# Retimed lag schedule for the epilogue of the second adjacency sweep, with a separate lag for the square root

A Trainium2 kernel in raw Bass, reviewed for correctness before it was run.

## The reference

~~~python
import numpy as np
import jax
import jax.numpy as jnp
def _softmax(x, axis=-1):
    return jax.nn.softmax(x, axis=axis)
def _gelu(x):
    return jax.nn.gelu(x, approximate=True)
def _silu(x):
    return jax.nn.silu(x)
def _sigmoid(x):
    return jax.nn.sigmoid(x)
def _layernorm(x, axis=-1, eps=1e-05):
    m = jnp.mean(x, axis=axis, keepdims=True)
    v = jnp.var(x, axis=axis, keepdims=True)
    return (x - m) / jnp.sqrt(v + eps)
def _scatter_add(tgt, idx, src, axis=0):
    return tgt.at[idx].add(src)
def _segment_sum(src, seg, n):
    return jax.ops.segment_sum(src, seg, n)
kernel_name = 'mk_adj_resnorm_d2_adj_r2_2e016f'
def setup_inputs(seed: int=0):
    np.random.seed(seed)
    _w = jnp.asarray
    def _rec_inputs():
        import jax
        import jax.numpy as jnp
        _gk = jax.random.key(seed)
        x = -0.0005207 + 1.001 * jax.random.normal(jax.random.fold_in(_gk, 1), (4096, 128), jnp.float32)
        _w = (1.0 + jnp.arange(4096, dtype=jnp.float32)) ** (-0.5)
        _w = _w / _w.mean()
        _pij = jnp.clip(0.00195312 * _w[:, None] * _w[None, :], 0.0, 1.0)
        _a = jax.random.uniform(jax.random.fold_in(_gk, 2), (4096, 4096)) < _pij
        _a = jnp.logical_or(_a, jnp.eye(4096, dtype=bool))
        _af = _a.astype(jnp.float32)
        _af = _af * jax.random.uniform(jax.random.fold_in(_gk, 3), (4096, 4096), jnp.float32, 0.05, 1)
        adj = _af
        return (x, adj)
    x, adj = _rec_inputs()
    def _L0_gnn_setup():
        import jax, jax.numpy as jnp
        import numpy as np
        N = 4096
        D = 128
        L = 3
        def _cxin_conv(x, a, eps, W, b):
            ax = a @ x
            h = ax + (1.0 + eps[0]) * ax
            for i in range(L):
                h = jax.nn.relu(h @ W[i].T + b[i])
            return h
        key = jax.random.key(seed)
        ks = jax.random.split(key, 8)
        s = 1.0 / np.sqrt(D)
        return {'x1': jax.random.normal(ks[0], (N, D), jnp.float32), 'x2': jax.random.normal(ks[1], (N, D), jnp.float32), 'G1': jax.random.uniform(ks[2], (N, N), jnp.float32), 'G2': jax.random.uniform(ks[3], (N, N), jnp.float32), 'eps1': jnp.zeros((1,), jnp.float32), 'eps2': jnp.zeros((1,), jnp.float32), 'W1': jax.random.normal(ks[4], (L, D, D), jnp.float32) * s, 'b1': jnp.zeros((L, D), jnp.float32), 'W2': jax.random.normal(ks[5], (L, D, D), jnp.float32) * s, 'b2': jnp.zeros((L, D), jnp.float32), 'Wm': jax.random.normal(ks[6], (D, 2 * D), jnp.float32) * (1.0 / np.sqrt(2 * D)), 'bm': jnp.zeros((D,), jnp.float32)}
    _L0_gnn_all = _L0_gnn_setup()
    _L0_gnn_in = {k: v for k, v in _L0_gnn_all.items() if k in ('x2', 'eps1', 'eps2', 'W1', 'b1', 'W2', 'b2', 'Wm', 'bm')}
    del _L0_gnn_all
    def _L1_gnn_setup():
        import jax, jax.numpy as jnp
        import numpy as np
        N = 4096
        F_IN = 128
        F_OUT = 128
        key = jax.random.key(seed)
        k1, k2, k3 = jax.random.split(key, 3)
        H = jax.random.normal(k1, (N, F_IN), dtype=jnp.float32)
        A_tilde = jax.random.uniform(k2, (N, N), dtype=jnp.float32)
        limit = np.sqrt(6.0 / (F_IN + F_OUT)).astype(np.float32)
        W = jax.random.uniform(k3, (F_IN, F_OUT), dtype=jnp.float32, minval=-limit, maxval=limit)
        return {'H': H, 'A_tilde': A_tilde, 'W': W}
    _L1_gnn_all = _L1_gnn_setup()
    _L1_gnn_in = {k: v for k, v in _L1_gnn_all.items() if k in ('W',)}
    del _L1_gnn_all
    return {'x': x, 'adj': adj, 'L0_gnn_x2': _L0_gnn_in['x2'], 'L0_gnn_eps1': _L0_gnn_in['eps1'], 'L0_gnn_eps2': _L0_gnn_in['eps2'], 'L0_gnn_W1': _L0_gnn_in['W1'], 'L0_gnn_b1': _L0_gnn_in['b1'], 'L0_gnn_W2': _L0_gnn_in['W2'], 'L0_gnn_b2': _L0_gnn_in['b2'], 'L0_gnn_Wm': _L0_gnn_in['Wm'], 'L0_gnn_bm': _L0_gnn_in['bm'], 'L1_gnn_W': _L1_gnn_in['W']}
def reference(x, adj, L0_gnn_x2, L0_gnn_eps1, L0_gnn_eps2, L0_gnn_W1, L0_gnn_b1, L0_gnn_W2, L0_gnn_b2, L0_gnn_Wm, L0_gnn_bm, L1_gnn_W):
    import jax
    import jax.numpy as jnp
    def _L0_gnn_ref(x1, x2, G1, G2, eps1, eps2, W1, b1, W2, b2, Wm, bm):
        import jax, jax.numpy as jnp
        import numpy as np
        N = 4096
        D = 128
        L = 3
        def _cxin_conv(x, a, eps, W, b):
            ax = a @ x
            h = ax + (1.0 + eps[0]) * ax
            for i in range(L):
                h = jax.nn.relu(h @ W[i].T + b[i])
            return h
        out1 = _cxin_conv(x1, G1, eps1, W1, b1)
        out2 = _cxin_conv(x2, G2, eps2, W2, b2)
        merged = jnp.concatenate((out1, out2), axis=1)
        return merged @ Wm.T + bm
    def _L1_gnn_ref(H, A_tilde, W):
        import jax, jax.numpy as jnp
        import numpy as np
        N = 4096
        F_IN = 128
        F_OUT = 128
        d_inv_sqrt = jnp.sum(A_tilde, axis=1) ** (-0.5)
        A_norm = d_inv_sqrt[:, None] * A_tilde * d_inv_sqrt[None, :]
        H_next = A_norm @ H @ W
        return jax.nn.relu(H_next)
    x = _layernorm(x + _L0_gnn_ref(x, L0_gnn_x2, adj, adj, L0_gnn_eps1, L0_gnn_eps2, L0_gnn_W1, L0_gnn_b1, L0_gnn_W2, L0_gnn_b2, L0_gnn_Wm, L0_gnn_bm), axis=-1)
    x = _layernorm(x + _L1_gnn_ref(x, adj, L1_gnn_W), axis=-1)
    return x
_drawn_inputs = setup_inputs
def setup_inputs(seed=0):
    import zlib
    import numpy as np
    out = dict(_drawn_inputs(seed))
    spreads = {'L0_gnn_b1': (0.0, 0.1), 'L0_gnn_b2': (0.0, 0.1), 'L0_gnn_bm': (0.0, 0.1)}
    factors = {}
    for name, (base, spread) in spreads.items():
        noise = np.random.default_rng([zlib.crc32(name.encode()), seed]).standard_normal(out[name].shape)
        drawn = base * np.exp(spread * noise) if base else spread * noise
        out[name] = jnp.asarray(drawn.astype(out[name].dtype))
    for name, factor in factors.items():
        out[name] = (out[name] * factor).astype(out[name].dtype)
    return out
~~~

## The kernel before

This version passed the check below.

~~~python
import concourse.bass as bass
from concourse import mybir
F32 = mybir.dt.float32
F32R = mybir.dt.float32r
ALU = mybir.AluOpType
ACT = mybir.ActivationFunctionType
P = 128
N = 4096
D = 128
BLOCK = 512
NB = N // BLOCK
JT = BLOCK // P
UT = 2
UNIT = UT * BLOCK
UPC = JT // UT
UPB = NB * UPC
LAYERS = 3
LN_EPS = 1e-5
EARLY = 2
ORDER = list(range(NB - 1, NB - 1 - EARLY, -1)) + list(range(NB - EARLY))
POS = {b: k for k, b in enumerate(ORDER)}
HB = NB - EARLY
RAW_SLOTS = 8
SPLIT_SLOTS = 4
SEQ = [0, 7, 1, 6, 2, 5, 3, 4]
SWEEP2 = [(i, [b for b in range(min(i, HB), NB)]) for i in SEQ]
UNITS2 = [(i, b, u) for i, blocks in SWEEP2 for b in blocks for u in range(UPC)]
N1 = NB * UPB
FIRST = [min(m for m, x in enumerate(UNITS2) if x[0] == i) for i in SEQ]
LAST = [max(m for m, x in enumerate(UNITS2) if x[0] == i) for i in SEQ]
AGG_LAG, OUT_LAG, RELU_LAG, ADD_LAG, STATS_LAG, MOMENTS_LAG, ROOT_LAG, RSTD_LAG, NORM_LAG = \
    8, 8, 12, 13, 14, 15, 16, 17, 18
STEPS2 = len(UNITS2) + NORM_LAG + 1
PAIRS = NB // 2
SPLIT2 = [(pair, br) for pair in (3, 0, 1) for br in range(2)] + \
    [(None, s) for s in range(SPLIT_SLOTS)] + [(2, br) for br in range(2)]
SPLIT2_SLOTS = len(SPLIT2)
FREED_BY = [max(POS[2 * pair], POS[2 * pair + 1]) * UPC + UPC - 1 if pair is not None
            else UPB - SPLIT_SLOTS + s for pair, s in SPLIT2]
PRE = 6
PRE_AFTER = {FREED_BY[m] + SPLIT_SLOTS: [q for q in range(PRE) if FREED_BY[q] == FREED_BY[m]]
             for m in range(PRE)}
N7 = (NB - 1) * UPB
TAIL = []
for u in range(UPB):
    TAIL += [("turn", u)] + [("sweep2", m) for m in PRE_AFTER.get(u, [])]
TAIL += [("sweep2", m) for m in range(PRE, len(UNITS2))]
AT_TURN = {u: N7 + k for k, (kind, u) in enumerate(TAIL) if kind == "turn"}
AT_SWEEP2 = {m: N7 + k for k, (kind, m) in enumerate(TAIL) if kind == "sweep2"}
W_LAYER = [[(3 * br + l) * D for l in range(LAYERS)] for br in range(2)]
W_MERGE = [6 * D, 7 * D]
W_GCN = 8 * D
B_LAYER = [[3 * br + l for l in range(LAYERS)] for br in range(2)]
TURNS = (NB - 2) // 2
HID_STEPS = 2 * (LAYERS + 1)
MLP_STEPS = 2 * LAYERS
def build(nc, adj, x1, x2, weights, biases, eps, bm, out):
    from contextlib import ExitStack
    with ExitStack() as ctx:
        def sb(name, shape, dt=F32):
            return ctx.enter_context(nc.sbuf_tensor(name, shape, dt))
        def bank(name):
            return ctx.enter_context(nc.psum_tensor(name, [P, BLOCK], F32))
        def sem(name):
            return ctx.enter_context(nc.semaphore(name))
        x_hi = [sb(f"x{br}_hi", [P, NB * BLOCK], F32R) for br in range(2)]
        x_lo = [sb(f"x{br}_lo", [P, NB * BLOCK], F32R) for br in range(2)]
        hs_hi = sb("hs_hi", [P, NB * BLOCK], F32R)
        hs_lo = sb("hs_lo", [P, NB * BLOCK], F32R)
        res = sb("res", [P, NB * BLOCK])
        part = sb("part", [P, NB * BLOCK])
        raw = sb("raw", [P, RAW_SLOTS * UNIT])
        a_hi = sb("a_hi", [P, SPLIT_SLOTS * UNIT], F32R)
        a_lo = sb("a_lo", [P, SPLIT_SLOTS * UNIT], F32R)
        rowacc = sb("rowacc", [P, UNIT])
        rowsum = sb("rowsum", [P, BLOCK])
        hid = [sb(f"hid{br}", [P, BLOCK]) for br in range(2)]
        wts = sb("wts", [P, 9 * D])
        bias = sb("bias", [P, 6])
        gain = sb("gain", [P, 2])
        bm_all = sb("bm_all", [P, D])
        ones = sb("ones", [P, 1])
        dinv = sb("dinv", [P, NB * JT])
        stats = sb("stats", [P, JT * 6])
        meanvar = sb("meanvar", [P, JT * 2])
        rstd = sb("rstd", [P, JT])
        shift = sb("shift", [P, JT])
        root = sb("root", [P, 3 * JT])
        dcur = sb("dcur", [P, JT])
        sum_bank = [[bank(f"sum{par}{br}") for br in range(2)] for par in range(2)]
        ah_bank = bank("ah")
        mlp_bank = [bank(f"mlp{br}") for br in range(2)]
        mix_bank = bank("mix")
        ah2_bank = [sum_bank[0][0], ah_bank]
        z_bank = [sum_bank[0][1], sum_bank[1][1]]
        s_x = [sem(f"x_loaded{k}") for k in range(NB)]
        s_xh = sem("x_hi_ready")
        s_xp = sem("x_parts_ready")
        s_res = sem("x_plus_bm")
        s_w = sem("weights_loaded")
        s_ones = sem("ones_ready")
        s_gain = sem("gain_ready")
        s_raw = [sem(f"raw_loaded{s}") for s in range(RAW_SLOTS)]
        s_hi = sem("a_hi_ready")
        s_lo = sem("a_lo_ready")
        s_used = sem("split_slots_free")
        s_acc = sem("rowacc_step")
        s_hid = sem("hidden_ready")
        s_mlp = sem("layer_done")
        s_deg = sem("degree_done")
        s_dinv = sem("dinv_ready")
        s_mix = sem("mix_done")
        s_ln = sem("ln_step")
        s_h = sem("h_ready")
        s_part = sem("part_saved")
        s_agg = sem("agg_ready")
        s_z = sem("z_done")
        s_relu = sem("relu_ready")
        s_ln2 = sem("ln2_step")
        s_root = sem("root_step")
        s_tick = sem("vector_tick")
        s_shift = sem("shift_ready")
        s_sqrt = sem("sqrt_done")
        s_fin = sem("result_ready")
        s_out = sem("last_stored")
        s_out_pool = sem("others_stored")
        block = ctx.enter_context(nc.Block())
        LN_STEPS = 6
        LN2_STEPS = 4
        ROOT_STEPS = 4
        def slot(n):
            return raw[:, (n % RAW_SLOTS) * UNIT:(n % RAW_SLOTS + 1) * UNIT]
        def split(s):
            return a_hi, a_lo, slice((s % SPLIT_SLOTS) * UNIT, (s % SPLIT_SLOTS + 1) * UNIT)
        def split2(m):
            pair, s = SPLIT2[m % SPLIT2_SLOTS]
            if pair is None:
                return split(s)
            return x_hi[s], x_lo[s], slice(pair * UNIT, (pair + 1) * UNIT)
        def free2(m):
            if m < SPLIT2_SLOTS:
                return SPLIT_SLOTS + N7 + FREED_BY[m] + 1
            return SPLIT_SLOTS + N1 + m - SPLIT2_SLOTS + 1
        def loads(n):
            return 16 * (n // RAW_SLOTS + 1)
        def cols(t, b, n=1):
            return t[:, b * BLOCK:(b + n) * BLOCK]
        def stage(k):
            return cols(part, k)
        @block.sync
        def _(sp):
            def load_x(k):
                sp.dma_start(cols(res, ORDER[k]), x1[ORDER[k]]).then_inc(s_x[k], 16)
                sp.dma_start(stage(k), x2[ORDER[k]]).then_inc(s_x[k], 16)
            load_x(0)
            for n in range(UPB):
                if n >= RAW_SLOTS:
                    sp.wait_ge(s_lo, n - RAW_SLOTS + 1)
                sp.dma_start(slot(n), adj[n]).then_inc(s_raw[n % RAW_SLOTS], 16)
                if n == 0:
                    load_x(1)
                if n == 4:
                    sp.dma_start(wts[:, :], weights).then_inc(s_w, 16)
                if n % UPC == UPC - 1 and n // UPC + 2 < NB:
                    load_x(n // UPC + 2)
            with sp.Fori(UPB // RAW_SLOTS, N7 // RAW_SLOTS) as turn:
                for s in range(RAW_SLOTS):
                    n = turn * RAW_SLOTS + s
                    sp.wait_ge(s_lo, turn * RAW_SLOTS + (s - RAW_SLOTS + 1))
                    sp.dma_start(slot(s), adj[bass.ds(n, 1)].rearrange("a p f -> p (a f)"))\
                      .then_inc(s_raw[s], 16)
            for n, (kind, k) in enumerate(TAIL, N7):
                if kind == "turn":
                    source = N7 + k
                else:
                    i, b, u = UNITS2[k]
                    source = i * UPB + POS[b] * UPC + u
                sp.wait_ge(s_lo, n - RAW_SLOTS + 1)
                sp.dma_start(slot(n), adj[source]).then_inc(s_raw[n % RAW_SLOTS], 16)
            sp.wait_ge(s_fin, NB)
            sp.dma_start(out[SEQ[-1]], cols(res, SEQ[-1])).then_inc(s_out, 16)
            sp.wait_ge(s_out, 16)
        @block.gpsimd
        def _(pool):
            pool.memset(ones[:, :], 1.0).then_inc(s_ones, 1)
            pool.wait_ge(s_w, 64)
            pool.wait_ge(s_xp, 2 * NB)
            for b in range(NB):
                r = cols(res, b).rearrange("p (t d) -> p t d", d=D)
                pool.tensor_tensor(r, r, bm_all[:, None, :].to_broadcast([P, JT, D]),
                                   ALU.add).then_inc(s_res, 1)
            for q, i in enumerate(SEQ[:-1]):
                pool.wait_ge(s_fin, q + 1)
                pool.dma_start(out[i], cols(res, i)).then_inc(s_out_pool, 16)
            pool.wait_ge(s_out_pool, 16 * (NB - 1))
        @block.scalar
        def _(act):
            act.dma_start(bias[:, :], biases).then_inc(s_w, 16)
            act.dma_start(bm_all[:, :], bm.to_broadcast([P, D])).then_inc(s_w, 16)
            act.dma_start(gain[:, :], eps.to_broadcast([P, 2])).then_inc(s_w, 16)
            def high(s, loaded, free, to):
                hi, _, c = to
                act.wait_ge(s_raw[s % RAW_SLOTS], loaded)
                act.wait_ge(s_used, free)
                nc.scalar.activation(hi[:, c], slot(s), ACT.Copy).then_inc(s_hi, 1)
            def high2(m):
                high(AT_SWEEP2[m], loads(AT_SWEEP2[m]), free2(m), split2(m))
            def sums_out(m, par):
                act.wait_ge(s_used, (m + 1) * UPB + SPLIT_SLOTS)
                for br in range(2):
                    nc.scalar.activation(hid[br][:, :], sum_bank[par][br][:, :], ACT.Identity,
                                         scale=gain[:, br:br + 1]).then_inc(s_hid, 1)
            def relus(m, l):
                for br in range(2):
                    act.wait_ge(s_mlp, m * MLP_STEPS + (2 * l + br + 1))
                    c = B_LAYER[br][l]
                    nc.scalar.activation(hid[br][:, :], mlp_bank[br][:, :], ACT.Relu,
                                         bias=bias[:, c:c + 1]).then_inc(s_hid, 1)
            def save_part(m):
                nc.scalar.activation(part[:, bass.ds(m * BLOCK, BLOCK)], ah_bank[:, :],
                                     ACT.Copy).then_inc(s_part, 1)
            def x_high(q):
                k, br = q // 2, q % 2
                act.wait_ge(s_x[k], 32)
                nc.scalar.activation(cols(x_hi[br], ORDER[k]), cols(res, ORDER[k]) if br == 0 else stage(k),
                                     ACT.Copy).then_inc(s_xh, 1)
            def block_turn(g, par, has_part=lambda step: step(), last=False):
                for u in range(UPB):
                    if last:
                        high(AT_TURN[u], loads(AT_TURN[u]), g * UPB + u + 1, split(u))
                        for m in PRE_AFTER.get(u, []):
                            high2(m)
                    else:
                        high(u, g * loads(UPB - 1) + loads(u), g * UPB + (u + 1), split(u))
                    if isinstance(g, int) and g == 0 and u + 2 < 2 * NB:
                        x_high(u + 2)
                    if isinstance(g, int) and g == 0:
                        continue
                    if u == 2:
                        sums_out(g - 1, 1 - par)
                    if u == 3:
                        relus(g - 1, 0)
                        square_root((g - 1) * 2)
                    if u == 4:
                        relus(g - 1, 1)
                        relus(g - 1, 2)
                        has_part(lambda: save_part(g - 1))
                    if u == 6:
                        square_root((g - 1) * 2 + 1)
            def square_root(call):
                act.wait_ge(s_root, call * ROOT_STEPS + 1)
                nc.scalar.activation(root[:, JT:2 * JT], root[:, 0:JT], ACT.Sqrt).then_inc(s_sqrt, 1)
            def not_first(step):
                with act.If(turn > 0):
                    step()
            act.sem_inc(s_part, 1)
            x_high(0)
            x_high(1)
            block_turn(0, 0)
            act.wait_ge(s_gain, 1)
            with act.Fori(0, TURNS) as turn:
                block_turn(turn * 2 + 1, 1, not_first)
                block_turn(turn * 2 + 2, 0)
            block_turn(NB - 1, 1, last=True)
            for m in range(PRE, STEPS2):
                if m < len(UNITS2):
                    high2(m)
                if m == PRE + 2:
                    sums_out(NB - 1, 1)
                    save_part(NB - 1)
                if m == PRE + 3:
                    relus(NB - 1, 0)
                    square_root((NB - 1) * 2)
                if m == PRE + 4:
                    relus(NB - 1, 1)
                    relus(NB - 1, 2)
                if m == PRE + 8:
                    square_root((NB - 1) * 2 + 1)
                for q, i in enumerate(SEQ):
                    if LAST[q] + RELU_LAG == m:
                        act.wait_ge(s_z, q + 1)
                        if q >= 2:
                            act.wait_ge(s_ln2, LN2_STEPS * (q - 2) + 1)
                        for t in range(JT):
                            o = (q % 2) * BLOCK + t * P
                            c = i * JT + t
                            ins = nc.scalar.activation(rowacc[:, o:o + D], z_bank[q % 2][:, t * D:(t + 1) * D],
                                                       ACT.Relu, scale=dinv[:, c:c + 1])
                        ins.then_inc(s_relu, 1)
                    if LAST[q] + ROOT_LAG == m:
                        square_root(2 * NB + q)
                    if LAST[q] + NORM_LAG == m:
                        act.wait_ge(s_shift, q + 1)
                        for t in range(JT):
                            r = res[:, i * BLOCK + t * D:i * BLOCK + (t + 1) * D]
                            ins = nc.scalar.activation(r, r, ACT.Identity, bias=shift[:, t:t + 1],
                                                       scale=rstd[:, t:t + 1])
                        ins.then_inc(s_fin, 1)
        @block.vector
        def _(dve):
            def x_low(q):
                k, br = q // 2, q % 2
                dve.wait_ge(s_xh, q + 1)
                nc.vector.tensor_tensor(cols(x_lo[br], ORDER[k]), cols(res, ORDER[k]) if br == 0 else stage(k),
                                        cols(x_hi[br], ORDER[k]).bitcast(F32), ALU.subtract).then_inc(s_xp, 1)
            def low(n, s, to):
                hi, lo, c = to
                dve.wait_ge(s_hi, n + 1)
                nc.vector.tensor_tensor(lo[:, c], slot(s), hi[:, c].bitcast(F32),
                                        ALU.subtract).then_inc(s_lo, 1)
            def low2(m):
                n = AT_SWEEP2[m]
                dve.wait_ge(s_raw[n % RAW_SLOTS], loads(n))
                low(n, n, split2(m))
            value, sroot, fix = root[:, 0:JT], root[:, JT:2 * JT], root[:, 2 * JT:3 * JT]
            def invert(call, r):
                base = call * ROOT_STEPS + 1
                dve.wait_ge(s_sqrt, call + 1)
                nc.vector.reciprocal(r, sroot).then_inc(s_root, 1)
                dve.wait_ge(s_root, base + 1)
                nc.vector.tensor_tensor(fix, r, r, ALU.mult).then_inc(s_root, 1)
            def newton(call, r, done):
                base = call * ROOT_STEPS + 1
                dve.wait_ge(s_root, base + 2)
                nc.vector.scalar_tensor_tensor(out=fix, in0=fix, scalar=-0.5, in1=value,
                                               op0=ALU.mult, op1=ALU.mult).then_inc(s_root, 1)
                dve.wait_ge(s_root, base + 3)
                nc.vector.scalar_tensor_tensor(out=r, in0=fix, scalar=1.5, in1=r,
                                               op0=ALU.add, op1=ALU.mult).then_inc(done, 1)
            def degree_value(m):
                dve.wait_ge(s_deg, m + 1)
                nc.vector.tensor_copy(value, mix_bank[:, 0:JT]).then_inc(s_root, 1)
            def degree(m):
                invert(m * 2, dcur[:, :])
                newton(m * 2, dcur[:, :], s_dinv)
                dve.wait_ge(s_dinv, 2 * m + 1)
                nc.vector.tensor_copy(dinv[:, bass.ds(m * JT, JT)], dcur[:, :]).then_inc(s_dinv, 1)
            def statistics(r, s, base):
                dve.wait_ge(s, base + 1)
                dve.sem_inc(s_tick)
                for t in range(JT):
                    ins = nc.vector.bn_stats(stats[:, 6 * t:6 * t + 6], r(t))
                ins.then_inc(s, 1)
            def moments(s, base):
                dve.wait_ge(s, base + 2)
                dve.sem_inc(s_tick)
                for t in range(JT):
                    ins = nc.vector.bn_aggr(meanvar[:, 2 * t:2 * t + 2], stats[:, 6 * t:6 * t + 6])
                ins.then_inc(s, 1)
                dve.wait_ge(s, base + 3)
                nc.vector.tensor_scalar(value, meanvar[:, 1:2 * JT:2], LN_EPS, None, ALU.add)\
                  .then_inc(s_root, 1)
            def h_rows(m):
                return lambda t: res[:, bass.ds(m * BLOCK + t * D, D)]
            def h_add(m):
                dve.wait_ge(s_mix, m + 1)
                dve.wait_ge(s_res, NB)
                r = res[:, bass.ds(m * BLOCK, BLOCK)]
                nc.vector.tensor_tensor(r, mix_bank[:, :], r, ALU.add).then_inc(s_ln, 1)
            def h_normalise(m):
                r = h_rows(m)
                dve.wait_ge(s_ln, m * LN_STEPS + 4)
                for t in range(JT):
                    ins = nc.vector.tensor_scalar(r(t), r(t), meanvar[:, 2 * t:2 * t + 1],
                                                  rstd[:, t:t + 1], ALU.subtract, ALU.mult)
                ins.then_inc(s_ln, 1)
            def h_high(m):
                r = h_rows(m)
                dve.wait_ge(s_ln, m * LN_STEPS + 5)
                for t in range(JT):
                    ins = nc.vector.tensor_scalar(hs_hi[:, bass.ds(m * BLOCK + t * D, D)], r(t),
                                                  dcur[:, t:t + 1], None, ALU.mult)
                ins.then_inc(s_ln, 1)
            def h_low(m):
                r = h_rows(m)
                dve.wait_ge(s_ln, m * LN_STEPS + 6)
                for t in range(JT):
                    c = bass.ds(m * BLOCK + t * D, D)
                    ins = nc.vector.scalar_tensor_tensor(
                        out=hs_lo[:, c], in0=r(t), scalar=dcur[:, t:t + 1], in1=hs_hi[:, c].bitcast(F32),
                        op0=ALU.mult, op1=ALU.subtract)
                ins.then_inc(s_h, 1)
            def make_h(m):
                base = m * LN_STEPS
                h_add(m)
                statistics(h_rows(m), s_ln, base)
                moments(s_ln, base)
                invert(m * 2 + 1, rstd[:, :])
                newton(m * 2 + 1, rstd[:, :], s_ln)
                h_normalise(m)
                h_high(m)
                h_low(m)
            ACC_STEPS = UPB + 1
            def block_turn(g, last=False):
                for u in range(UPB):
                    n = AT_TURN[u] if last else g * UPB + u
                    s = n if last else u
                    dve.wait_ge(s_raw[s % RAW_SLOTS], loads(s) if last else g * loads(UPB - 1) + loads(u))
                    if u == 0:
                        if not isinstance(g, int) or g > 0:
                            dve.wait_ge(s_acc, g * ACC_STEPS)
                        nc.vector.tensor_copy(rowacc[:, :], slot(s)).then_inc(s_acc, 1)
                    else:
                        dve.wait_ge(s_acc, g * ACC_STEPS + u)
                        nc.vector.tensor_tensor(rowacc[:, :], rowacc[:, :], slot(s), ALU.add)\
                          .then_inc(s_acc, 1)
                    if u == UPB - 1:
                        dve.wait_ge(s_acc, g * ACC_STEPS + UPB)
                        nc.vector.tensor_tensor(rowsum[:, :], rowacc[:, 0:BLOCK], rowacc[:, BLOCK:UNIT],
                                                ALU.add).then_inc(s_acc, 1)
                    low(n, s, split(u))
                    if last:
                        for m in PRE_AFTER.get(u, []):
                            low2(m)
                    if isinstance(g, int) and g == 0:
                        if u + 2 < 2 * NB:
                            x_low(u + 2)
                        continue
                    if u == 3:
                        degree_value(g - 1)
                    if u == 4:
                        degree(g - 1)
                    if u == 5:
                        make_h(g - 1)
            x_low(0)
            x_low(1)
            block_turn(0)
            dve.wait_ge(s_w, 64)
            nc.vector.tensor_scalar(gain[:, :], gain[:, :], 1.0, 1.0, ALU.add, ALU.add).then_inc(s_gain, 1)
            with dve.Fori(0, TURNS) as turn:
                block_turn(turn * 2 + 1)
                block_turn(turn * 2 + 2)
            block_turn(NB - 1, last=True)
            def aggregate(q, i):
                dve.wait_ge(s_used, SPLIT_SLOTS + N1 + LAST[q] + 1)
                if q >= 2:
                    dve.wait_ge(s_z, q - 1)
                if i == 0:
                    nc.vector.tensor_copy(hid[q % 2][:, :], ah2_bank[q % 2][:, :]).then_inc(s_agg, 1)
                else:
                    dve.wait_ge(s_part, NB)
                    nc.vector.tensor_tensor(hid[q % 2][:, :], ah2_bank[q % 2][:, :], cols(part, i),
                                            ALU.add).then_inc(s_agg, 1)
            def result(i):
                return lambda t: res[:, i * BLOCK + t * D:i * BLOCK + (t + 1) * D]
            h = NB - 1
            for m in range(PRE, STEPS2):
                if m < len(UNITS2):
                    low2(m)
                if m == PRE + 3:
                    degree_value(NB - 1)
                if m == PRE + 4:
                    degree(NB - 1)
                if m == PRE + 5:
                    h_add(h)
                if m == PRE + 6:
                    statistics(h_rows(h), s_ln, h * LN_STEPS)
                if m == PRE + 7:
                    moments(s_ln, h * LN_STEPS)
                if m == PRE + 8:
                    invert(h * 2 + 1, rstd[:, :])
                if m == PRE + 9:
                    newton(h * 2 + 1, rstd[:, :], s_ln)
                if m == PRE + 10:
                    h_normalise(h)
                if m == PRE + 11:
                    h_high(h)
                if m == PRE + 12:
                    h_low(h)
                for q, i in enumerate(SEQ):
                    base = LN2_STEPS * q
                    lag = m - LAST[q]
                    if lag == AGG_LAG:
                        aggregate(q, i)
                    if lag == ADD_LAG:
                        dve.wait_ge(s_relu, q + 1)
                        o = (q % 2) * BLOCK
                        nc.vector.tensor_tensor(cols(res, i), rowacc[:, o:o + BLOCK], cols(res, i), ALU.add)\
                          .then_inc(s_ln2, 1)
                    if lag == STATS_LAG:
                        statistics(result(i), s_ln2, base)
                    if lag == MOMENTS_LAG:
                        moments(s_ln2, base)
                    if lag == ROOT_LAG:
                        if q >= 1:
                            dve.wait_ge(s_fin, q)
                        invert(2 * NB + q, rstd[:, :])
                    if lag == RSTD_LAG:
                        newton(2 * NB + q, rstd[:, :], s_ln2)
                        dve.wait_ge(s_ln2, base + 4)
                        nc.vector.scalar_tensor_tensor(out=shift[:, :], in0=meanvar[:, 0:2 * JT:2], scalar=-1.0,
                                                       in1=rstd[:, :], op0=ALU.mult, op1=ALU.mult)\
                          .then_inc(s_shift, 1)
        @block.tensor
        def _(pe):
            pe.sem_inc(s_used, SPLIT_SLOTS)
            def product(acc, w_hi, w_lo, j, at, half, first, last, open_end=False):
                hi, lo, c = at
                wc = slice(j * P, (j + 1) * P)
                ac = slice(c.start + half * BLOCK, c.start + (half + 1) * BLOCK)
                nc.tensor.matmul(acc[:, :], w_hi[:, wc], hi[:, ac], start=first, stop=False,
                                 skip_group_check=open_end)
                nc.tensor.matmul(acc[:, :], w_hi[:, wc], lo[:, ac], start=False, stop=False,
                                 skip_group_check=open_end)
                return nc.tensor.matmul(acc[:, :], w_lo[:, wc], hi[:, ac], start=False, stop=last,
                                        skip_group_check=open_end)
            def degree(m):
                for t in range(JT):
                    mm = nc.tensor.matmul(mix_bank[:, t:t + 1], rowsum[:, t * P:(t + 1) * P], ones[:, :],
                                          start=True, stop=True)
                mm.then_inc(s_deg, 1)
            def layer(m, l):
                for br in range(2):
                    pe.wait_ge(s_hid, m * HID_STEPS + (2 * l + br + 1))
                    c = W_LAYER[br][l]
                    nc.tensor.matmul(mlp_bank[br][:, :], wts[:, c:c + D], hid[br][:, :],
                                     start=True, stop=True).then_inc(s_mlp, 1)
            def merge(m):
                pe.wait_ge(s_hid, (m + 1) * HID_STEPS)
                pe.wait_ge(s_dinv, 2 * m + 2)
                for t in range(JT):
                    for br in range(2):
                        mm = nc.tensor.matmul(mix_bank[:, t * D:(t + 1) * D], hid[br][:, t * P:(t + 1) * P],
                                              wts[:, W_MERGE[br]:W_MERGE[br] + D],
                                              start=(br == 0), stop=(br == 1))
                mm.then_inc(s_mix, 1)
            MLP_AT = {0: lambda m: degree(m), 1: lambda m: layer(m, 0), 2: lambda m: layer(m, 1),
                      3: lambda m: layer(m, 2), 4: lambda m: merge(m)}
            def block_turn(g, par, h_ready, last=False):
                for u in range(UPB):
                    k, b = u // UPC, ORDER[u // UPC]
                    j0 = b * JT + (u % UPC) * UT
                    if u % UPC == 0:
                        pe.wait_ge(s_xp, 2 * k + 2)
                    pe.wait_ge(s_lo, AT_TURN[u] + 1 if last else g * UPB + (u + 1))
                    def products_h():
                        pe.wait_ge(s_h, b + 1)
                        if b == 0 and u % UPC == 0:
                            pe.wait_ge(s_part, g)
                        for half in range(UT):
                            product(ah_bank, hs_hi, hs_lo, j0 + half, split(u), half,
                                    b == 0 and u % UPC == 0 and half == 0,
                                    u % UPC == UPC - 1 and half == UT - 1, open_end=True)
                    if b < HB:
                        h_ready(b, products_h)
                    for half in range(UT):
                        for br in range(2):
                            mm = product(sum_bank[par][br], x_hi[br], x_lo[br], j0 + half, split(u), half,
                                         u == 0 and half == 0, u == UPB - 1 and half == UT - 1)
                        if half == UT - 1:
                            mm.then_inc(s_used, 1)
                        if u * UT + half in MLP_AT and not (isinstance(g, int) and g == 0):
                            MLP_AT[u * UT + half](g - 1)
            def in_turn(first):
                def h_ready(b, step):
                    least = (b - first) // 2
                    if least < 0:
                        step()
                    else:
                        with pe.If(turn > least):
                            step()
                return h_ready
            block_turn(0, 0, lambda b, step: None)
            pe.wait_ge(s_ones, 1)
            pe.wait_ge(s_w, 64)
            with pe.Fori(0, TURNS) as turn:
                block_turn(turn * 2 + 1, 1, in_turn(1))
                block_turn(turn * 2 + 2, 0, in_turn(2))
            block_turn(NB - 1, 1, lambda b, step: step(), last=True)
            def out_product(q):
                pe.wait_ge(s_agg, q + 1)
                if q >= 2:
                    pe.wait_ge(s_relu, q - 1)
                for t in range(JT):
                    mm = nc.tensor.matmul(z_bank[q % 2][:, t * D:(t + 1) * D], hid[q % 2][:, t * P:(t + 1) * P],
                                          wts[:, W_GCN:W_GCN + D], start=True, stop=True)
                mm.then_inc(s_z, 1)
            for m, (i, b, u) in enumerate(UNITS2):
                q = SEQ.index(i)
                j0 = b * JT + u * UT
                if m == FIRST[q]:
                    if q == 1:
                        pe.wait_ge(s_part, NB)
                    if q >= 2:
                        pe.wait_ge(s_agg, q - 1)
                pe.wait_ge(s_h, b + 1)
                pe.wait_ge(s_lo, AT_SWEEP2[m] + 1)
                for half in range(UT):
                    mm = product(ah2_bank[q % 2], hs_hi, hs_lo, j0 + half, split2(m), half,
                                 m == FIRST[q] and half == 0, m == LAST[q] and half == UT - 1)
                    if half == UT - 1:
                        mm.then_inc(s_used, 1)
                    if m * UT + half in MLP_AT:
                        MLP_AT[m * UT + half](NB - 1)
                for ended in range(NB):
                    if LAST[ended] + OUT_LAG == m:
                        out_product(ended)
            for q in range(NB):
                if LAST[q] + OUT_LAG >= len(UNITS2):
                    out_product(q)
def kernel(x, adj, L0_gnn_x2, L0_gnn_eps1, L0_gnn_eps2, L0_gnn_W1, L0_gnn_b1, L0_gnn_W2, L0_gnn_b2,
           L0_gnn_Wm, L0_gnn_bm, L1_gnn_W):
    import numpy as np
    import concourse.bacc as bacc
    from concourse.bass_utils import run_bass_kernel_spmd
    def c(a):
        return np.ascontiguousarray(np.asarray(a))
    def by_tile(a):
        return c(np.asarray(a).reshape(NB, JT, P, D).transpose(0, 2, 1, 3).reshape(NB, P, BLOCK))
    a = np.asarray(adj).reshape(NB, BLOCK, NB, UPC, UT, P)[:, :, ORDER]
    units = c(a.transpose(0, 2, 3, 5, 4, 1).reshape(N1, P, UNIT))
    w1, w2, wm = np.asarray(L0_gnn_W1), np.asarray(L0_gnn_W2), np.asarray(L0_gnn_Wm)
    weights = c(np.concatenate([*(w.T for w in w1), *(w.T for w in w2), wm[:, :D].T, wm[:, D:].T,
                                np.asarray(L1_gnn_W)], axis=1))
    arrays = {
        "adj": units, "x1": by_tile(x), "x2": by_tile(L0_gnn_x2), "weights": weights,
        "biases": c(np.concatenate([np.asarray(L0_gnn_b1).T, np.asarray(L0_gnn_b2).T], axis=1)),
        "eps": c(np.concatenate([np.asarray(L0_gnn_eps1), np.asarray(L0_gnn_eps2)])[None, :]),
        "bm": c(np.asarray(L0_gnn_bm)[None, :]),
    }
    nc = bacc.Bacc("TRN2", target_bir_lowering=False, num_devices=1)
    args = [nc.dram_tensor(name, a.shape, F32, kind="ExternalInput").ap() for name, a in arrays.items()]
    args.append(nc.dram_tensor("out", (NB, P, BLOCK), F32, kind="ExternalOutput").ap())
    build(nc, *args)
    r = run_bass_kernel_spmd(nc, [arrays], core_ids=[0])
    out = r.results[0]["out"]
    return np.ascontiguousarray(out.reshape(NB, P, JT, D).transpose(0, 2, 1, 3).reshape(N, D))
~~~

## The change

The second sweep pipelines each output block's epilogue (aggregate, output product, ReLU, residual add, statistics, moments, square root, reciprocal root, normalise) behind the streaming of adjacency units, with fixed lags after the block's last unit. The change starts that chain four units earlier and spreads out its later stages, so that no engine waits long for another. It also gives ScalarE's square root its own `SQRT_LAG`, one step ahead of VectorE's `ROOT_LAG`, so that the root is ready when VectorE inverts it. The arithmetic and the streaming order stay the same.

~~~diff
--- before.py
+++ after.py
@@ -27,10 +27,10 @@
 UNITS2 = [(i, b, u) for i, blocks in SWEEP2 for b in blocks for u in range(UPC)]
 N1 = NB * UPB
 FIRST = [min(m for m, x in enumerate(UNITS2) if x[0] == i) for i in SEQ]
 LAST = [max(m for m, x in enumerate(UNITS2) if x[0] == i) for i in SEQ]
-AGG_LAG, OUT_LAG, RELU_LAG, ADD_LAG, STATS_LAG, MOMENTS_LAG, ROOT_LAG, RSTD_LAG, NORM_LAG = \
-    8, 8, 12, 13, 14, 15, 16, 17, 18
+AGG_LAG, OUT_LAG, RELU_LAG, ADD_LAG, STATS_LAG, MOMENTS_LAG, SQRT_LAG, ROOT_LAG, RSTD_LAG, NORM_LAG = \
+    4, 4, 8, 10, 11, 12, 14, 15, 16, 18
 STEPS2 = len(UNITS2) + NORM_LAG + 1
 PAIRS = NB // 2
 SPLIT2 = [(pair, br) for pair in (3, 0, 1) for br in range(2)] + \
     [(None, s) for s in range(SPLIT_SLOTS)] + [(2, br) for br in range(2)]
@@ -286,9 +286,9 @@
                             c = i * JT + t
                             ins = nc.scalar.activation(rowacc[:, o:o + D], z_bank[q % 2][:, t * D:(t + 1) * D],
                                                        ACT.Relu, scale=dinv[:, c:c + 1])
                         ins.then_inc(s_relu, 1)
-                    if LAST[q] + ROOT_LAG == m:
+                    if LAST[q] + SQRT_LAG == m:
                         square_root(2 * NB + q)
                     if LAST[q] + NORM_LAG == m:
                         act.wait_ge(s_shift, q + 1)
                         for t in range(JT):
~~~

## The check

The check is the build for the chip, then a run in the instruction-level simulator with its race detector on. The run must end, and the outputs must be finite and agree with the reference within bounds. The ways it can end:

A. it passes
B. a data race: two accesses to the same memory (SBUF, PSUM or DRAM) that nothing orders, a PSUM bank conflict among them
C. a semaphore race: a wait that different increments can meet, or an increment or clear that is not ordered with a wait and can change what the wait sees
D. deadlock or hang: instructions wait on each other for ever, whether the build finds the cycle, the simulator stops, or the run times out
E. NaN or inf turns up in an output or on the way
F. wrong values: finite, but they differ from the reference by more than the check allows
G. a read of memory that was never written or still holds another tile's data, or an access out of bounds
H. the build refuses the kernel: no space, an operand or instruction that the hardware rules do not allow, or a check of the builder such as low-precision accumulation
I. the chip stops the program with an error

## The review, before the run

**Unit counts.** `SEQ = [0, 7, 1, 6, 2, 5, 3, 4]` gives 16, 4, 14, 4, 12, 6, 10 and 8 units, 74 in all. `LAST` is therefore 15, 19, 33, 37, 49, 55, 65, 73. The tightest pairs, q=0→1 and q=2→3, are only 4 units apart.

**`s_ln2` counts (least trusted).** This semaphore is one running count with `LN2_STEPS = 4` per block: residual add, statistics, moments, and the last `newton` instruction. The waits use `base = LN2_STEPS * q`, so all four increments of block q must come before any increment of block q+1. Only VectorE increments it, in program order.

- Old lags: q=0 has ADD 28, STATS 29, MOMENTS 30, RSTD 32. q=1 has ADD 32, STATS 33. At step 32 the loop visits q=0 first, so its `newton` makes the count 4 and q=1's add makes it 5. `dve.wait_ge(s, base + 1)` then needs 5 and is met.
- New lags: q=0 has ADD 25, STATS 26, MOMENTS 27, ROOT 30, RSTD 31. q=1 has ADD 29, STATS 30, MOMENTS 31.

Tracing the new order, q=0 brings the count to 3 by step 27, and q=1's add at step 29 makes it 4. At step 30 VectorE runs `invert(2 * NB + q, rstd[:, :])` for q=0. It then enters `statistics(result(i), s_ln2, base)` for q=1 with base 4, which waits for 5.

The missing increment is q=0's `newton(2 * NB + q, rstd[:, :], s_ln2)` at step 31, behind that wait on the same engine. ScalarE only waits on `s_ln2`, and no other engine increments it. VectorE never moves again.

The others then starve. SyncE waits on `s_lo` for raw slots and TensorE waits on `s_lo` for its next unit. ScalarE stops at the latest in q=1's `square_root`, which needs `s_root` at 69. The q=2→3 pair has the same shape.

**Second concern, behind the first.** At step 31, q=0's `shift` instruction reads `meanvar` and q=1's `bn_aggr` overwrites it with no wait on `s_shift` between. With the old lags the overwrite came two steps later, and `low2(34)` waited on a ScalarE copy issued after ScalarE's `s_shift` wait. Execution does not reach this place.

**Steps before 30, checked.**
- `aggregate(0)` at step 19 waits for `SPLIT_SLOTS + N1 + LAST[q] + 1`, so unit 15 has left `ah2_bank[0]`. TensorE's units 16–19 use `ah_bank`, a different bank.
- `out_product(0)` follows unit 19 and waits `s_agg` ≥ 1. VectorE supplies this at step 19 after `low2(19)`, so there is no cycle there.
- The first unit of q=2, unit 20, waits `s_agg` ≥ 1 before reusing `ah2_bank[0]`.
- `z_bank[1]` was drained by `sums_out(NB - 1, 1)` at step 8. `out_product(1)` comes after unit 23.
- `hid` was last read by `merge(7)` at unit 2, before the `s_used` count that `aggregate` awaits.
- `s_part` reaches 1 + 6 + 1 = 8, so the waits on `NB` are met.
- Block 7's h chain occupies steps 9–18, so `stats`, `meanvar`, `rstd` and `root` are free by step 26.
- `s_root` for call 16 is 65 after the moments at 27. ScalarE's root at step 29 waits for exactly that, and `invert` at 30 finds `s_sqrt` at 17.
- ReLU at 23 and 27 writes the two halves of `rowacc`; the adds at 25 and 29 wait on `s_relu`.
- `free2(m)` looks 12 units back, so the split slots do not block these steps.

Shapes, layouts, dtypes, the host packing and the numerics are untouched.

Chances: A 2%, B 3%, C 1%, D 92%, E 0.5%, F 0.5%, G 0.5%, H 0.3%, I 0.2%.

Forecast: D

## The result

The version deadlocked.

~~~text
DeadlockException: Deadlock detected!
simulate(): machine quiescent with 22 timeline(s) still parked — deadlock:
  core 0 I-2202: parked on SemWait { wait: SyncWait { sync_type: semaphore, id: 137, ant_name: Some("ln2_step"), wait_mode: sem_ge_imm, wait_value: Some(5), wait_reg: None }, receive_overhead_ns: 11 }
  core 0 I-289: parked on SemWait { wait: SyncWait { sync_type: semaphore, id: 123, ant_name: Some("a_lo_ready"), wait_mode: sem_ge_imm, wait_value: Some(160), wait_reg: None }, receive_overhead_ns: 0 }
  core 0 I-375: parked on SemWait { wait: SyncWait { sync_type: semaphore, id: 142, ant_name: Some("result_ready"), wait_mode: sem_ge_imm, wait_value: Some(1), wait_reg: None }, receive_overhead_ns: 8 }
  core 0 I-4228: parked on DeviceAcquire { device: Engine { engine: PE, component: WAIT_STAGE }, role: OTHER, parts: DeviceParts { mask: 65535, mode: 0 } }
  core 0 I-4228: parked on SemWait { wait: SyncWait { sync_type: semaphore, id: 123, ant_name: Some("a_lo_ready"), wait_mode: sem_ge_imm, wait_value: Some(160), wait_reg: None }, receive_overhead_ns: 29 }
  core 0 I-4229: parked on DeviceAcquire { device: Engine { engine: PE, component: WAIT_STAGE }, role: OTHER, parts: DeviceParts { mask: 65535, mode: 0 } }
  core 0 I-4230: parked on DeviceAcquire { device: Engine { engine: PE, component: WAIT_STAGE }, role: OTHER, parts: DeviceParts { mask: 65535, mode: 0 } }
  core 0 I-4231: parked on DeviceAcquire { device: Engine { engine: PE, component: WAIT_STAGE }, role: OTHER, parts: DeviceParts { mask: 65535, mode: 0 } }
  core 0 I-4232: parked on DeviceAcquire { device: Engine { engine: PE, component: WAIT_STAGE }, role: OTHER, parts: DeviceParts { mask: 65535, mode: 0 } }
  core 0 I-4233: parked on DeviceAcquire { device: Engine { engine: PE, component: WAIT_STAGE }, role: OTHER, parts: DeviceParts { mask: 65535, mode: 0 } }
  core 0 I-4235: parked on DeviceAcquire { device: Engine { engine: PE, component: WAIT_STAGE }, role: OTHER, parts: DeviceParts { mask: 65535, mode: 0 } }
  core 0 I-976: parked on SemWait { wait: SyncWait { sync_type: semaphore, id: 140, ant_name: Some("shift_ready"), wait_mode: sem_ge_imm, wait_value: Some(1), wait_reg: None }, receive_overhead_ns: 8 }
  core 0 I-977: parked on DeviceAcquire { device: Engine { engine: Activation, component: WAIT_STAGE }, role: OTHER, parts: DeviceParts { mask: 65535, mode: 0 } }
  core 0 I-978: parked on DeviceAcquire { device: Engine { engine: Activation, component: WAIT_STAGE }, role: OTHER, parts: DeviceParts { mask: 65535, mode: 0 } }
[cut]
~~~

## Why

The fault is in the new lag tuple, `4, 4, 8, 10, 11, 12, 14, 15, 16, 18`. It breaks the counting of `s_ln2` ("ln2_step"). That semaphore is one running count with `LN2_STEPS = 4` per block, and only VectorE increments it. VectorE's waits for block q start from `base = LN2_STEPS * q`, so they assume that block q-1 has already given all four of its increments.

For q=0, `LAST` is 15; for q=1 it is 19. VectorE's order is as follows.

- Steps 25, 26, 27: q=0 add, statistics, moments. The count is 3.
- Step 29: q=1 add. The count is 4.
- Step 30: q=0 `invert(2 * NB + q, rstd[:, :])`, then q=1 `statistics(result(i), s_ln2, base)`, whose `dve.wait_ge(s, base + 1)` asks for 5.
- Step 31: q=0 `newton(2 * NB + q, rstd[:, :], s_ln2)`, which carries the missing increment.

The waiter stands at step 30 and the holder at step 31 of the same in-order engine. VectorE waits on itself. The first tool line is this wait: "ln2_step", value 5.

The other lines follow from VectorE stopping after `low2(30)`.

- `AT_SWEEP2[m]` is 128 + m from unit 6 on, so `s_lo` stands at 159.
- TensorE's unit 31 asks `AT_SWEEP2[m] + 1` = 160. SyncE's load 167 asks `n - RAW_SLOTS + 1` = 160. These are the two "a_lo_ready" waits.
- ScalarE reaches step 33, where q=0's normalise asks `act.wait_ge(s_shift, q + 1)`, that is "shift_ready" 1. Its producer follows the `newton` of step 31.
- GpSimd asks "result_ready" 1, which ScalarE's normalise would give.

With blocks 4 units apart, the loop avoids this stop when `RSTD_LAG` is at most `STATS_LAG` + 4. The new values give 16 against 15, one step too late. To keep each block's four increments together, `RSTD_LAG` must be at most `ADD_LAG` + 4; the old values, 17 and 13, met that exactly. The pair q=2 and q=3 is also 4 units apart and would stop the same way if reached. The other gaps (14, 12, 6, 10, 8) are wide enough.

No repair is shown. A small one, not run, keeps 4, 4, 8 for `AGG_LAG`, `OUT_LAG` and `RELU_LAG`, puts ADD, STATS, MOMENTS, ROOT, RSTD and NORM back to 13, 14, 15, 16, 17, 18, and sets `SQRT_LAG` to 16. At step 32 q=0's `newton` then comes first and q=1's add second, as in the version that passed. That removes the cause. Shortening only `RSTD_LAG` to 15 would not be sound: q=1's add at step 29 would already have made the count 4, so the later `dve.wait_ge(s_ln2, base + 4)` could pass before `newton` had written `rstd`.

The new `SQRT_LAG` and ScalarE's changed `if` are not the cause: VectorE got past `invert`, which waits for that square root.

The evidence does not settle whether the earlier three lags are clean for all eight blocks, nor whether the reuse of `meanvar` under the new lags is a race. The run stopped before either, and the message is cut.

## On a chip

The chip would hang as well, since VectorE's queue is strict FIFO, as the Trainium skill's page "PSUM — Partial Sum Buffer" states, and the increment lies behind the wait. This rests on that page and on the code; no chip run is shown.

## The review in hindsight

The review was right in both letter and cause. The deciding step was to compute `LAST`, take the closest pair, and list VectorE's increments of `s_ln2` in step order under the old and the new lags. That gave a count of 4 against a wait for 5 at step 30, with the fourth increment of q=0 at step 31 on the same engine. The tool names the same semaphore and value.

It placed ScalarE "at the latest in q=1's `square_root`", needing `s_root` at 69. That bound holds but is loose. In step 33 the loop visits q=0 first, so ScalarE stops at the "shift_ready" wait for 1, just before that call. This does not touch the conclusion.

## What to carry to other kernels

When several pipelined items share one counting semaphore with a base of steps times item, all increments of one item must be issued before the next item's waits count on them. After any change of lags, take the smallest distance between neighbouring items and check that the last increment's lag is at most the first increment's lag plus that distance, and strictly less unless the earlier item is visited first within a step, as it is here. A wait whose only producer comes later in the same engine's program order can never be met, so list increments and waits per engine in step order before trusting a retimed schedule.
